# A change to a kernel

A Trainium2 kernel in Tile for eight cores. Each change is traced through the code before it is run; then its result is given, and at the end why.

## The inputs

From the reference program:

~~~python
kernel_name = 'mk_adj_preln_d1_adj_r2_6c73da'
_drawn_inputs = setup_float32
def setup_float32(seed: int=0):
    np.random.seed(seed)
    _w = jnp.asarray
    def _rec_inputs():
        import jax
        import jax.numpy as jnp
        _gk = jax.random.key(0)
        x = -0.0005207 + 1.001 * jax.random.normal(jax.random.fold_in(_gk, 1), (16, 512, 128), jnp.float32)
        _a = jax.random.bernoulli(jax.random.fold_in(_gk, 2), 0.03125, (16, 512, 512))
        _a = jnp.logical_or(_a, jnp.swapaxes(_a, -1, -2))
        _a = jnp.logical_or(_a, jnp.eye(512, dtype=bool))
        _af = _a.astype(jnp.float32)
        _af = _af * jax.random.uniform(jax.random.fold_in(_gk, 3), (16, 512, 512), jnp.float32, 0.05, 1)
        adj = _af
        return (x, adj)
    x, adj = _rec_inputs()
    def _L0_gnn_setup():
        import jax, jax.numpy as jnp
        import numpy as np
        B, N, F = (8, 512, 128)
        OUT, REL = (128, 16)
        NADJ = 7
        key = jax.random.key(0)
        k0, k1, k2, k3, k4 = jax.random.split(key, 5)
        features = jax.random.normal(k0, (B, N, F), dtype=jnp.float32)
        A1 = jax.random.uniform(k1, (B, N, N), dtype=jnp.float32)
        A2 = jax.random.uniform(k2, (B, N, N), dtype=jnp.float32)
        W = jax.random.normal(k3, (NADJ, F + REL, OUT), dtype=jnp.float32) * 0.05
        W_edges = jnp.ones((NADJ, REL), dtype=jnp.float32)
        b = jax.random.uniform(k4, (N, OUT), dtype=jnp.float32, minval=-0.05, maxval=0.05)
        return {'features': features, 'A1': A1, 'A2': A2, 'W': W, 'W_edges': W_edges, 'b': b}
    _L0_gnn_all = _L0_gnn_setup()
    _L0_gnn_in = {k: v for k, v in _L0_gnn_all.items() if k in ('W', 'W_edges', 'b')}
    del _L0_gnn_all
    return {'x': x, 'adj': adj, 'L0_gnn_W': _L0_gnn_in['W'], 'L0_gnn_W_edges': _L0_gnn_in['W_edges'], 'L0_gnn_b': _L0_gnn_in['b']}
def setup_float32(seed=0):
    import zlib
    import numpy as np
    out = dict(_drawn_inputs(seed))
    spreads = {'L0_gnn_W_edges': (1.0, 0.2)}
    factors = {'L0_gnn_b': 8.0}
    for name, (base, spread) in spreads.items():
        noise = np.random.default_rng([zlib.crc32(name.encode()), seed]).standard_normal(out[name].shape)
        drawn = base * np.exp(spread * noise) if base else spread * noise
        out[name] = jnp.asarray(drawn.astype(out[name].dtype))
    for name, factor in factors.items():
        out[name] = (out[name] * factor).astype(out[name].dtype)
    return out
def setup_inputs():
    return {k: jnp.asarray(v).astype(jnp.bfloat16) for k, v in setup_float32(0).items()}
~~~

## The kernel

This version passes the check below.

~~~python
import concourse.bass as bass
from concourse import mybir
from concourse.libnrt import (
    PhysicalAddress,
    get_dma_mask_from_physical,
    logical_to_physical_core_id,
)
F32 = mybir.dt.float32
BF = mybir.dt.bfloat16
ACT = mybir.ActivationFunctionType
ALU = mybir.AluOpType
ENG = mybir.EngineType
CORES = ("core_a", "core_b", "hbm")
ADJ = (0, 1, 3, 4)
EYE = (2, 5, 6)
def input_shard_spec():
    return {"x": (CORES, None, None), "adj": (CORES, None, None)}
def kernel(tc, ins, outs):
    nc = tc.nc
    x, adj, W, We, b = (ins[k] for k in ("x", "adj", "L0_gnn_W", "L0_gnn_W_edges", "L0_gnn_b"))
    out = outs[0]
    NB, N, F, R, T = 2, 512, 128, 7, 4
    from contextlib import ExitStack
    with ExitStack() as st:
        const = st.enter_context(tc.tile_pool(name="const", bufs=1))
        work = st.enter_context(tc.tile_pool(name="work", bufs=2))
        big = st.enter_context(tc.tile_pool(name="big", bufs=1))
        psA = st.enter_context(tc.tile_pool(name="psA", bufs=2, space=bass.MemoryType.PSUM))
        psG = st.enter_context(tc.tile_pool(name="psG", bufs=2, space=bass.MemoryType.PSUM))
        psO = st.enter_context(tc.tile_pool(name="psO", bufs=3, space=bass.MemoryType.PSUM))
        psS = st.enter_context(tc.tile_pool(name="psS", bufs=1, space=bass.MemoryType.PSUM))
        xs = big.tile([128, NB, T, F], BF, name="xs")
        A = [big.tile([128, T, N], BF, name=f"A{i}") for i in range(NB)]
        Wm = const.tile([128, R, 128], BF, name="Wm")
        Wr = const.tile([16, R, 128], BF, name="Wr")
        WeT = const.tile([16, R], BF, name="WeT")
        bs = const.tile([128, T, 128], BF, name="bs")
        nc.sync.dma_start(xs[:], x.rearrange("b (p t) f -> p b t f", t=T))
        nc.scalar.dma_start(Wm[:], W[:, 0:F, :].rearrange("r f o -> f r o"))
        for i in range(NB):
            nc.sync.dma_start(A[i][:], adj[i].rearrange("(p t) m -> p t m", t=T))
        with nc.allow_non_contiguous_dma(reason="tiny"):
            nc.scalar.dma_start(WeT[:], We.rearrange("r d -> d r"))
        nc.scalar.dma_start(Wr[:], W[:, F : F + 16, :].rearrange("r d o -> d r o"))
        nc.scalar.dma_start(bs[:], b.rearrange("(p t) o -> p t o", t=T))
        ident = const.tile([128, 128], BF, name="ident")
        nc.gpsimd.memset(ident[:], 0.0)
        nc.gpsimd.affine_select(
            out=ident[:], in_=ident[:], compare_op=ALU.not_equal, fill=1.0, base=0,
            pattern=[[-1, 128]], channel_multiplier=1,
        )
        ones = const.tile([128, 1], BF, name="ones")
        nc.gpsimd.memset(ones[:], 1.0)
        ccol = const.tile([128, R], F32, name="ccol")
        crow = const.tile([128, 4, 128], BF, name="crow")
        pc = psS.tile([128, 512], F32, name="pc", tag="s")
        for r in range(R):
            nc.tensor.matmul(pc[:, r : r + 1], lhsT=Wr[:, r, :], rhs=WeT[:, r : r + 1], start=True, stop=True)
        nc.vector.tensor_copy(ccol[:], pc[:, 0:R])
        WeB = const.tile([16, 4, 128], BF, name="WeB")
        for k, r in enumerate(ADJ):
            nc.vector.tensor_copy(WeB[:, k, :], WeT[:, r : r + 1].to_broadcast([16, 128]))
        pc2 = psS.tile([128, 512], F32, name="pc2", tag="s")
        for k, r in enumerate(ADJ):
            nc.tensor.matmul(pc2[:, k * 128 : (k + 1) * 128], lhsT=WeB[:, k, :], rhs=Wr[:, r, :], start=True, stop=True)
        nc.vector.tensor_copy(crow[:].rearrange("p k o -> p (k o)"), pc2[:])
        NT = NB * T
        sts = const.tile([128, NT, 6], F32, name="sts")
        for k in range(NT):
            nc.vector.bn_stats(sts[:, k, :], xs[:, k // T, k % T, :])
        mv = const.tile([128, NT, 2], F32, name="mv")
        for k in range(NT):
            nc.vector.bn_aggr(mv[:, k, :], sts[:, k, :])
        rstd = const.tile([128, NT], F32, name="rstd")
        nmr = const.tile([128, NT], F32, name="nmr")
        eps = const.tile([128, 1], F32, name="eps")
        nc.vector.memset(eps[:], 1e-5)
        nc.scalar.activation(rstd[:], mv[:, :, 1], ACT.Sqrt, bias=eps[:], scale=1.0)
        nc.vector.reciprocal(rstd[:], rstd[:])
        nc.vector.scalar_tensor_tensor(nmr[:], mv[:, :, 0], -1.0, rstd[:], op0=ALU.mult, op1=ALU.mult)
        xb = big.tile([128, NB, T, F], BF, name="xb")
        mine = [big.tile([128, T, F], BF, name=f"mine{i}") for i in range(NB)]
        gath = [big.tile([128, 8, T, F], BF, name=f"gath{i}") for i in range(NB)]
        for i in range(NB):
            nc.gpsimd.tensor_tensor(xb[:, i], xs[:, i], bs[:], op=ALU.add)
            h = work.tile([128, T, F], BF, name="h")
            for t in range(T):
                k = i * T + t
                nc.scalar.activation(h[:, t, :], xs[:, i, t, :], ACT.Relu, bias=nmr[:, k : k + 1], scale=rstd[:, k : k + 1])
            AT = work.tile([128, T, N], BF, name="AT")
            for t1 in range(T):
                pt = psA.tile([128, N], BF, name="pt")
                for t in range(T):
                    nc.tensor.transpose(pt[:, t * 128 : (t + 1) * 128], A[i][:, t, t1::4], ident[:])
                nc.vector.tensor_copy(AT[:, t1, :], pt[:])
            ph = psS.tile([128, N], BF, name="ph", tag="s")
            for t in range(T):
                nc.tensor.transpose(ph[:, t * 128 : (t + 1) * 128], h[:, t, :], ident[:])
            hT = work.tile([128, N], BF, name="hT")
            nc.scalar.copy(hT[:], ph[:])
            pr = psS.tile([128, 8], F32, name="pr", tag="s")
            for t1 in range(T):
                for t in range(T):
                    nc.tensor.matmul(pr[:, 4 + t1 : 5 + t1], lhsT=A[i][:, t, t1::4], rhs=ones[:], start=(t == 0), stop=(t == T - 1))
            for t in range(T):
                for t1 in range(T):
                    nc.tensor.matmul(pr[:, t : t + 1], lhsT=AT[:, t1, t * 128 : (t + 1) * 128], rhs=ones[:], start=(t1 == 0), stop=(t1 == T - 1))
            rs = work.tile([128, 8], F32, name="rs")
            nc.vector.tensor_copy(rs[:], pr[:])
            dg = work.tile([128, 8, 128], BF, name="dg")
            for k in range(8):
                nc.gpsimd.tensor_scalar(dg[:, k, :], ident[:], rs[:, k : k + 1], 1.0, op0=ALU.mult, op1=ALU.mult)
            pg2 = psG.tile([128, N], F32, name="pg2", tag="g")
            for t in range(T):
                nc.tensor.matmul(pg2[:], lhsT=h[:, t, :], rhs=A[i][:, t, :], start=(t == 0), stop=(t == T - 1))
            G2 = work.tile([128, T, 128], BF, name="G2")
            nc.scalar.copy(G2[:], pg2[:].rearrange("f (p t) -> f t p", t=T))
            pg1 = psG.tile([128, N], F32, name="pg1", tag="g")
            for t in range(T):
                nc.tensor.matmul(pg1[:], lhsT=h[:, t, :], rhs=AT[:, t, :], start=(t == 0), stop=(t == T - 1))
            G1 = work.tile([128, N], BF, name="G1")
            nc.scalar.copy(G1[:], pg1[:])
            G = {0: G1[:], 1: G1[:], 3: G2[:].rearrange("f t p -> f (t p)"), 4: G2[:].rearrange("f t p -> f (t p)")}
            e = []
            for r in EYE:
                po = psO.tile([128, N], F32, name="po", tag="o")
                nc.tensor.matmul(po[:], lhsT=Wm[:, r, :], rhs=hT[:], start=True, stop=True)
                er = work.tile([128, N], BF, name=f"er{r}")
                nc.scalar.activation(er[:], po[:], ACT.Identity, bias=ccol[:, r : r + 1], scale=1.0)
                e.append(er)
            acc = work.tile([128, N], BF, name="acc0")
            nc.vector.tensor_tensor(acc[:], e[0][:], e[1][:], op=ALU.max)
            acc2 = work.tile([128, N], BF, name="acc1")
            nc.vector.tensor_tensor(acc2[:], acc[:], e[2][:], op=ALU.max)
            acc = acc2
            for k, r in enumerate(ADJ):
                po = psO.tile([128, N], F32, name="po", tag="o")
                nc.tensor.matmul(po[:], lhsT=Wm[:, r, :], rhs=G[r], start=True, stop=False)
                for t in range(T):
                    d = t + (0 if r < 2 else 4)
                    nc.tensor.matmul(po[:, t * 128 : (t + 1) * 128], lhsT=crow[:, k, :], rhs=dg[:, d, :], start=False, stop=(t == T - 1))
                nacc = work.tile([128, N], BF, name=f"nacc{k}")
                nc.vector.tensor_tensor(nacc[:], po[:], acc[:], op=ALU.max)
                acc = nacc
            pf = psS.tile([128, N], BF, name="pf", tag="s")
            for t in range(T):
                nc.tensor.transpose(pf[:, t * 128 : (t + 1) * 128], acc[:, t * 128 : (t + 1) * 128], ident[:])
            nc.vector.tensor_tensor(mine[i][:].rearrange("p t f -> p (t f)"), pf[:], xb[:, i].rearrange("p t f -> p (t f)"), op=ALU.add)
        ov = out.rearrange("(c i) (p t) o -> p c i t o", i=NB, t=T)
        with tc.collective(
            replica_groups=[list(range(8))], shared_outs=[g[:] for g in gath], sems=NB
        ) as cc:
            for arm in tc.SwitchCoreId([ENG.Pool, ENG.SP], n=512):
                rank = arm.logical % 8
                base = arm.logical - rank
                node = arm.node_id_4
                dst = PhysicalAddress.from_phys(
                    logical_to_physical_core_id(base, node, trn_type="TRN2"), node_id=node
                )
                masks = [
                    get_dma_mask_from_physical(
                        logical_to_physical_core_id(base + q, node, trn_type="TRN2"),
                        logical_to_physical_core_id(base, node, trn_type="TRN2"),
                    )
                    for q in range(8)
                ]
                if rank == 0:
                    cc.wait_entry_barrier(synchronizes=[g[:] for g in gath])
                    tot = sum(bin(m).count("1") for m in masks[1:])
                    for i in range(NB):
                        cc.wait_inc(cc.sems[i], tot, acquire=[gath[i][:]])
                        nc.sync.dma_start(ov[:, 0, i], mine[i][:])
                        nc.sync.dma_start(ov[:, 1:, i], gath[i][:, 1:])
                else:
                    for i in range(NB):
                        cc.remote_dma(
                            gath[i][:, rank], mine[i][:], remote_sem=cc.sems[i],
                            pid=dst.pnc, routing_id=dst.rid, dma_engine_mask=masks[rank],
                        )
~~~

## The check

Each version is built for the chip and then run in the instruction-level simulator with its race detector on. The run must end, and the outputs must be finite and agree with the reference within bounds. A version can fail by a data race, a semaphore race, a deadlock, NaN or inf, wrong values, a read of memory that it has not written, or a refusal by the build. The simulator fills memory that was never written with NaN and refuses most reads of bytes that still belong to an earlier tile. Tile gives a tile its slot at its first write; tiles of one tag take their slots in the order in which the code first writes them, while other ready work may be reordered; a deadlock over slots is found when the kernel is built. The race detector takes semaphore waits and drains, with what follows from them, as order. Queue order serves between TensorE's matmuls and transposes, except in the row-tile case below; on another engine it does not order a compute instruction's write after an earlier compute instruction's read, whatever the distance. It also counts as data races, when nothing orders them, two engines on one PSUM bank and 32-partition quadrant, reads included; two matmuls from different row tiles of one tiling mode into one bank and quadrant; and two Pool instructions in which different Q7 cores both read or both write the same 16 partitions, the cores being counted from each operand's start partition. A wait on an engine's compute instruction covers its earlier compute instructions. Most reads of SBUF or PSUM bytes last written under another tensor's name are refused, padding included.

## Change 1, to the kernel above

~~~diff
--- before.py
+++ after.py
@@ -10,6 +10,7 @@
 ACT = mybir.ActivationFunctionType
 ALU = mybir.AluOpType
 ENG = mybir.EngineType
+AX = mybir.AxisListType
 CORES = ("core_a", "core_b", "hbm")
 ADJ = (0, 1, 3, 4)
 EYE = (2, 5, 6)
@@ -20,135 +21,217 @@
     x, adj, W, We, b = (ins[k] for k in ("x", "adj", "L0_gnn_W", "L0_gnn_W_edges", "L0_gnn_b"))
     out = outs[0]
     NB, N, F, R, T = 2, 512, 128, 7, 4
+    H = 2
     from contextlib import ExitStack
     with ExitStack() as st:
         const = st.enter_context(tc.tile_pool(name="const", bufs=1))
         work = st.enter_context(tc.tile_pool(name="work", bufs=2))
         big = st.enter_context(tc.tile_pool(name="big", bufs=1))
-        psA = st.enter_context(tc.tile_pool(name="psA", bufs=2, space=bass.MemoryType.PSUM))
+        psT = st.enter_context(tc.tile_pool(name="psT", bufs=2, space=bass.MemoryType.PSUM))
         psG = st.enter_context(tc.tile_pool(name="psG", bufs=2, space=bass.MemoryType.PSUM))
-        psO = st.enter_context(tc.tile_pool(name="psO", bufs=3, space=bass.MemoryType.PSUM))
-        psS = st.enter_context(tc.tile_pool(name="psS", bufs=1, space=bass.MemoryType.PSUM))
+        psO = st.enter_context(tc.tile_pool(name="psO", bufs=2, space=bass.MemoryType.PSUM))
+        psS = st.enter_context(tc.tile_pool(name="psS", bufs=2, space=bass.MemoryType.PSUM))
         xs = big.tile([128, NB, T, F], BF, name="xs")
         A = [big.tile([128, T, N], BF, name=f"A{i}") for i in range(NB)]
         Wm = const.tile([128, R, 128], BF, name="Wm")
         Wr = const.tile([16, R, 128], BF, name="Wr")
         WeT = const.tile([16, R], BF, name="WeT")
         bs = const.tile([128, T, 128], BF, name="bs")
-        nc.sync.dma_start(xs[:], x.rearrange("b (p t) f -> p b t f", t=T))
-        nc.scalar.dma_start(Wm[:], W[:, 0:F, :].rearrange("r f o -> f r o"))
-        for i in range(NB):
-            nc.sync.dma_start(A[i][:], adj[i].rearrange("(p t) m -> p t m", t=T))
-        with nc.allow_non_contiguous_dma(reason="tiny"):
-            nc.scalar.dma_start(WeT[:], We.rearrange("r d -> d r"))
-        nc.scalar.dma_start(Wr[:], W[:, F : F + 16, :].rearrange("r d o -> d r o"))
-        nc.scalar.dma_start(bs[:], b.rearrange("(p t) o -> p t o", t=T))
+        warm = const.tile([128, N], BF, name="warm")
         ident = const.tile([128, 128], BF, name="ident")
-        nc.gpsimd.memset(ident[:], 0.0)
-        nc.gpsimd.affine_select(
-            out=ident[:], in_=ident[:], compare_op=ALU.not_equal, fill=1.0, base=0,
-            pattern=[[-1, 128]], channel_multiplier=1,
-        )
         ones = const.tile([128, 1], BF, name="ones")
-        nc.gpsimd.memset(ones[:], 1.0)
-        ccol = const.tile([128, R], F32, name="ccol")
-        crow = const.tile([128, 4, 128], BF, name="crow")
-        pc = psS.tile([128, 512], F32, name="pc", tag="s")
-        for r in range(R):
-            nc.tensor.matmul(pc[:, r : r + 1], lhsT=Wr[:, r, :], rhs=WeT[:, r : r + 1], start=True, stop=True)
-        nc.vector.tensor_copy(ccol[:], pc[:, 0:R])
-        WeB = const.tile([16, 4, 128], BF, name="WeB")
-        for k, r in enumerate(ADJ):
-            nc.vector.tensor_copy(WeB[:, k, :], WeT[:, r : r + 1].to_broadcast([16, 128]))
-        pc2 = psS.tile([128, 512], F32, name="pc2", tag="s")
-        for k, r in enumerate(ADJ):
-            nc.tensor.matmul(pc2[:, k * 128 : (k + 1) * 128], lhsT=WeB[:, k, :], rhs=Wr[:, r, :], start=True, stop=True)
-        nc.vector.tensor_copy(crow[:].rearrange("p k o -> p (k o)"), pc2[:])
-        NT = NB * T
-        sts = const.tile([128, NT, 6], F32, name="sts")
-        for k in range(NT):
-            nc.vector.bn_stats(sts[:, k, :], xs[:, k // T, k % T, :])
-        mv = const.tile([128, NT, 2], F32, name="mv")
-        for k in range(NT):
-            nc.vector.bn_aggr(mv[:, k, :], sts[:, k, :])
-        rstd = const.tile([128, NT], F32, name="rstd")
-        nmr = const.tile([128, NT], F32, name="nmr")
-        eps = const.tile([128, 1], F32, name="eps")
-        nc.vector.memset(eps[:], 1e-5)
-        nc.scalar.activation(rstd[:], mv[:, :, 1], ACT.Sqrt, bias=eps[:], scale=1.0)
-        nc.vector.reciprocal(rstd[:], rstd[:])
-        nc.vector.scalar_tensor_tensor(nmr[:], mv[:, :, 0], -1.0, rstd[:], op0=ALU.mult, op1=ALU.mult)
+        rs = [const.tile([128, 128], BF, name=f"rs{i}") for i in range(NB)]
+        WeB = const.tile([16, R, 128], BF, name="WeB")
+        crow = const.tile([128, 512], BF, name="crow")
+        crowE = const.tile([128, 384], BF, name="crowE")
+        cz = const.tile([128, T, 512], BF, name="cz")
+        sts = const.tile([128, NB, T, 6], F32, name="sts")
+        mv = const.tile([128, NB, T, 2], F32, name="mv")
+        rstd = const.tile([128, NB, T], F32, name="rstd")
+        nmr = const.tile([128, NB, T], F32, name="nmr")
         xb = big.tile([128, NB, T, F], BF, name="xb")
-        mine = [big.tile([128, T, F], BF, name=f"mine{i}") for i in range(NB)]
-        gath = [big.tile([128, 8, T, F], BF, name=f"gath{i}") for i in range(NB)]
-        for i in range(NB):
-            nc.gpsimd.tensor_tensor(xb[:, i], xs[:, i], bs[:], op=ALU.add)
-            h = work.tile([128, T, F], BF, name="h")
+        mine = [[big.tile([128, 2, F], BF, name=f"mine{i}{q}") for q in range(H)] for i in range(NB)]
+        gath = [[big.tile([128, 8, 2, F], BF, name=f"gath{i}{q}") for q in range(H)] for i in range(NB)]
+        h = [big.tile([128, T, F], BF, name=f"h{i}") for i in range(NB)]
+        hT = [big.tile([128, N], BF, name=f"hT{i}") for i in range(NB)]
+        AT = [big.tile([128, T, T, 128], BF, name=f"AT{i}") for i in range(NB)]
+        G1 = [big.tile([128, N], BF, name=f"G1{i}") for i in range(NB)]
+        G2 = [big.tile([128, T, 128], BF, name=f"G2{i}") for i in range(NB)]
+        rsT = [big.tile([128, 128], BF, name=f"rsT{i}") for i in range(NB)]
+        ey = [big.tile([128, T, 3, 128], BF, name=f"ey{i}") for i in range(NB)]
+        eyc = [big.tile([128, T, 3, 128], BF, name=f"eyc{i}") for i in range(NB)]
+        em = [big.tile([128, T, 128], BF, name=f"em{i}") for i in range(NB)]
+        em2 = [big.tile([128, T, 128], BF, name=f"em2{i}") for i in range(NB)]
+        am = [[big.tile([128, 2, 128], BF, name=f"am{i}{q}") for q in range(H)] for i in range(NB)]
+        om = [[big.tile([128, 2, 128], BF, name=f"om{i}{q}") for q in range(H)] for i in range(NB)]
+        with tc.manual_schedule(engines={ENG.PE, ENG.DVE, ENG.Activation, ENG.Pool, ENG.SP}):
+            def ld_x(eng, i):
+                eng.dma_start(xs[:, i], x[i].rearrange("(p t) f -> p t f", t=T))
+            def ld_a(eng, i, q):
+                eng.dma_start(A[i][:, 2 * q : 2 * q + 2, :], adj[i].rearrange("(p t) m -> p t m", t=T)[:, 2 * q : 2 * q + 2, :])
+            ld_x(nc.sync, 0)
+            ld_a(nc.scalar, 0, 0)
+            ld_a(nc.sync, 0, 1)
+            ld_x(nc.scalar, 1)
+            nc.scalar.dma_start(Wm[:], W[:, 0:F, :].rearrange("r f o -> f r o"))
+            with nc.allow_non_contiguous_dma(reason="tiny"):
+                nc.sync.dma_start(WeT[:], We.rearrange("r d -> d r"))
+            nc.sync.dma_start(Wr[:], W[:, F : F + 16, :].rearrange("r d o -> d r o"))
+            ld_a(nc.sync, 1, 0)
+            ld_a(nc.sync, 1, 1)
+            nc.sync.dma_start(bs[:], b.rearrange("(p t) o -> p t o", t=T))
+            nc.vector.memset(warm[:], 0.0)
+            nc.gpsimd.memset(ident[:], 0.0)
+            nc.gpsimd.affine_select(
+                out=ident[:], in_=ident[:], compare_op=ALU.not_equal, fill=1.0, base=0,
+                pattern=[[-1, 128]], channel_multiplier=1,
+            )
+            nc.gpsimd.memset(ones[:], 1.0)
+            for i in range(NB):
+                nc.gpsimd.memset(rs[i][:], 0.0)
+            pw = psS.tile([128, 512], F32, name="pw", tag="s")
+            for _ in range(8):
+                nc.tensor.matmul(pw[:], lhsT=warm[:, 0:128], rhs=warm[:], start=True, stop=True)
+            def stats(i):
+                for t in range(T):
+                    nc.vector.bn_stats(sts[:, i, t, :], xs[:, i, t, :])
+                for t in range(T):
+                    nc.vector.bn_aggr(mv[:, i, t, :], sts[:, i, t, :])
+                nc.gpsimd.tensor_scalar(rstd[:, i, :], mv[:, i, :, 1], 1e-5, -0.5, op0=ALU.add, op1=ALU.pow)
+                nc.vector.scalar_tensor_tensor(nmr[:, i, :], mv[:, i, :, 0], -1.0, rstd[:, i, :], op0=ALU.mult, op1=ALU.mult)
+            def norm(i):
+                for t in range(T):
+                    nc.scalar.activation(h[i][:, t, :], xs[:, i, t, :], ACT.Relu, bias=nmr[:, i, t : t + 1], scale=rstd[:, i, t : t + 1])
+            pts = {}
+            def at_pe(i, q):
+                pt = psT.tile([128, T, 2, 128], BF, name="pt")
+                for t1 in range(T):
+                    for t in range(2):
+                        nc.tensor.transpose(pt[:, t1, t, :], A[i][:, 2 * q + t, t1::4], ident[:])
+                pts[i, q] = pt
+            def at_ev(i, q):
+                nc.vector.tensor_copy(AT[i][:, :, 2 * q : 2 * q + 2, :], pts[i, q][:])
+            prs = {}
+            def rs_pe(i):
+                pr = psS.tile([128, 8], F32, name="pr", tag="s")
+                prs[i] = pr
+                for t1 in range(T):
+                    for t in range(T):
+                        nc.tensor.matmul(pr[:, 4 + t1 : 5 + t1], lhsT=A[i][:, t, t1::4], rhs=ones[:], start=(t == 0), stop=(t == T - 1))
+                for t in range(T):
+                    for t1 in range(T):
+                        nc.tensor.matmul(pr[:, t : t + 1], lhsT=AT[i][:, t1, t, :], rhs=ones[:], start=(t1 == 0), stop=(t1 == T - 1))
+            def rs_ev(i):
+                nc.vector.tensor_copy(rs[i][:, 0:8], prs[i][:])
+            def rst_pe(i):
+                pq = psS.tile([128, 128], BF, name="pq", tag="s")
+                nc.tensor.transpose(pq[:], rs[i][:], ident[:])
+                nc.scalar.copy(rsT[i][:], pq[:])
+            def ht_pe(i):
+                ph = psS.tile([128, N], BF, name="ph", tag="s")
+                for t in range(T):
+                    nc.tensor.transpose(ph[:, t * 128 : (t + 1) * 128], h[i][:, t, :], ident[:])
+                nc.scalar.copy(hT[i][:], ph[:])
+            def g2_pe(i):
+                pg = psG.tile([128, N], F32, name="pg", tag="g")
+                for t in range(T):
+                    nc.tensor.matmul(pg[:], lhsT=h[i][:, t, :], rhs=A[i][:, t, :], start=(t == 0), stop=(t == T - 1))
+                nc.scalar.copy(G2[i][:], pg[:].rearrange("f (p t) -> f t p", t=T))
+            def g1_pe(i):
+                pg = psG.tile([128, N], F32, name="pg", tag="g")
+                for t in range(T):
+                    nc.tensor.matmul(pg[:], lhsT=h[i][:, t, :], rhs=AT[i][:, t].rearrange("j t p -> j (t p)"), start=(t == 0), stop=(t == T - 1))
+                nc.scalar.copy(G1[i][:], pg[:])
+            def eye(i, t):
+                pe = psS.tile([128, 384], F32, name="pe", tag="s")
+                nc.tensor.matmul(pe[:, 0:128], lhsT=hT[i][:, t * 128 : (t + 1) * 128], rhs=Wm[:, 2, :], start=True, stop=True)
+                nc.tensor.matmul(pe[:, 128:384], lhsT=hT[i][:, t * 128 : (t + 1) * 128], rhs=Wm[:, 5:7, :].rearrange("f r o -> f (r o)"), start=True, stop=True)
+                nc.scalar.copy(ey[i][:, t], pe[:].rearrange("p (r o) -> p r o", r=3))
+            def eye_c(i):
+                for q in range(H):
+                    nc.gpsimd.tensor_tensor(
+                        eyc[i][:, 2 * q : 2 * q + 2].rearrange("p t r o -> p t (r o)"),
+                        ey[i][:, 2 * q : 2 * q + 2].rearrange("p t r o -> p t (r o)"),
+                        crowE[:].unsqueeze(1).to_broadcast([128, 2, 384]), op=ALU.add,
+                    )
+            def eye_max(i):
+                nc.vector.tensor_tensor(em[i][:], eyc[i][:, :, 0, :], eyc[i][:, :, 1, :], op=ALU.max)
+                nc.vector.tensor_tensor(em2[i][:], em[i][:], eyc[i][:, :, 2, :], op=ALU.max)
+            def adj_t(i, t):
+                po = psO.tile([128, 4, 128], F32, name="po")
+                nc.tensor.matmul(po[:].rearrange("p r o -> p (r o)"), lhsT=rsT[i][:], rhs=cz[:, t, :], start=True, stop=False)
+                nc.tensor.matmul(po[:, 0:2, :].rearrange("p r o -> p (r o)"), lhsT=G1[i][:, t * 128 : (t + 1) * 128], rhs=Wm[:, 0:2, :].rearrange("f r o -> f (r o)"), start=False, stop=True)
+                nc.tensor.matmul(po[:, 2:4, :].rearrange("p r o -> p (r o)"), lhsT=G2[i][:, t, :], rhs=Wm[:, 3:5, :].rearrange("f r o -> f (r o)"), start=False, stop=True)
+                nc.vector.tensor_reduce(am[i][t // 2][:, t % 2, :], po[:].rearrange("p r o -> p o r"), axis=AX.X, op=ALU.max)
+            def fin(i, q):
+                nc.vector.tensor_tensor(om[i][q][:], am[i][q][:], em2[i][:, 2 * q : 2 * q + 2, :], op=ALU.max)
+                nc.vector.tensor_tensor(mine[i][q][:], om[i][q][:], xb[:, i, 2 * q : 2 * q + 2, :], op=ALU.add)
+            stats(0)
+            norm(0)
+            at_pe(0, 0)
+            at_ev(0, 0)
+            at_pe(0, 1)
+            at_ev(0, 1)
+            for r in range(R):
+                nc.gpsimd.tensor_copy(WeB[:, r, :], WeT[:, r : r + 1].to_broadcast([16, 128]))
+            pc2 = psG.tile([128, 512], F32, name="pc2", tag="g")
+            for k, r in enumerate(ADJ):
+                nc.tensor.matmul(pc2[:, k * 128 : (k + 1) * 128], lhsT=WeB[:, r, :], rhs=Wr[:, r, :], start=True, stop=True)
+            nc.scalar.copy(crow[:], pc2[:])
+            pc3 = psG.tile([128, 384], F32, name="pc3", tag="g")
+            for k, r in enumerate(EYE):
+                nc.tensor.matmul(pc3[:, k * 128 : (k + 1) * 128], lhsT=WeB[:, r, :], rhs=Wr[:, r, :], start=True, stop=True)
+            nc.scalar.copy(crowE[:], pc3[:])
+            nc.gpsimd.affine_select(
+                out=cz[:].rearrange("p t (s o) -> p t s o", s=2),
+                in_=crow[:].rearrange("p (s o) -> p s o", s=2).unsqueeze(1).to_broadcast([128, T, 2, 256]),
+                compare_op=ALU.is_equal, fill=0.0, base=0,
+                pattern=[[-1, T], [-4, 2], [0, 256]], channel_multiplier=1,
+            )
+            stats(1)
+            ht_pe(0)
+            g2_pe(0)
+            g1_pe(0)
+            rs_pe(0)
+            rs_ev(0)
             for t in range(T):
-                k = i * T + t
-                nc.scalar.activation(h[:, t, :], xs[:, i, t, :], ACT.Relu, bias=nmr[:, k : k + 1], scale=rstd[:, k : k + 1])
-            AT = work.tile([128, T, N], BF, name="AT")
-            for t1 in range(T):
-                pt = psA.tile([128, N], BF, name="pt")
-                for t in range(T):
-                    nc.tensor.transpose(pt[:, t * 128 : (t + 1) * 128], A[i][:, t, t1::4], ident[:])
-                nc.vector.tensor_copy(AT[:, t1, :], pt[:])
-            ph = psS.tile([128, N], BF, name="ph", tag="s")
+                eye(0, t)
+            rst_pe(0)
+            nc.gpsimd.tensor_tensor(xb[:, 0], xs[:, 0], bs[:], op=ALU.add)
+            eye_c(0)
+            at_pe(1, 0)
+            at_ev(1, 0)
+            at_pe(1, 1)
+            at_ev(1, 1)
+            norm(1)
+            adj_t(0, 0)
+            adj_t(0, 1)
+            eye_max(0)
+            fin(0, 0)
+            ht_pe(1)
+            g2_pe(1)
+            adj_t(0, 2)
+            adj_t(0, 3)
+            fin(0, 1)
+            g1_pe(1)
+            rs_pe(1)
+            rs_ev(1)
             for t in range(T):
-                nc.tensor.transpose(ph[:, t * 128 : (t + 1) * 128], h[:, t, :], ident[:])
-            hT = work.tile([128, N], BF, name="hT")
-            nc.scalar.copy(hT[:], ph[:])
-            pr = psS.tile([128, 8], F32, name="pr", tag="s")
-            for t1 in range(T):
-                for t in range(T):
-                    nc.tensor.matmul(pr[:, 4 + t1 : 5 + t1], lhsT=A[i][:, t, t1::4], rhs=ones[:], start=(t == 0), stop=(t == T - 1))
-            for t in range(T):
-                for t1 in range(T):
-                    nc.tensor.matmul(pr[:, t : t + 1], lhsT=AT[:, t1, t * 128 : (t + 1) * 128], rhs=ones[:], start=(t1 == 0), stop=(t1 == T - 1))
-            rs = work.tile([128, 8], F32, name="rs")
-            nc.vector.tensor_copy(rs[:], pr[:])
-            dg = work.tile([128, 8, 128], BF, name="dg")
-            for k in range(8):
-                nc.gpsimd.tensor_scalar(dg[:, k, :], ident[:], rs[:, k : k + 1], 1.0, op0=ALU.mult, op1=ALU.mult)
-            pg2 = psG.tile([128, N], F32, name="pg2", tag="g")
-            for t in range(T):
-                nc.tensor.matmul(pg2[:], lhsT=h[:, t, :], rhs=A[i][:, t, :], start=(t == 0), stop=(t == T - 1))
-            G2 = work.tile([128, T, 128], BF, name="G2")
-            nc.scalar.copy(G2[:], pg2[:].rearrange("f (p t) -> f t p", t=T))
-            pg1 = psG.tile([128, N], F32, name="pg1", tag="g")
-            for t in range(T):
-                nc.tensor.matmul(pg1[:], lhsT=h[:, t, :], rhs=AT[:, t, :], start=(t == 0), stop=(t == T - 1))
-            G1 = work.tile([128, N], BF, name="G1")
-            nc.scalar.copy(G1[:], pg1[:])
-            G = {0: G1[:], 1: G1[:], 3: G2[:].rearrange("f t p -> f (t p)"), 4: G2[:].rearrange("f t p -> f (t p)")}
-            e = []
-            for r in EYE:
-                po = psO.tile([128, N], F32, name="po", tag="o")
-                nc.tensor.matmul(po[:], lhsT=Wm[:, r, :], rhs=hT[:], start=True, stop=True)
-                er = work.tile([128, N], BF, name=f"er{r}")
-                nc.scalar.activation(er[:], po[:], ACT.Identity, bias=ccol[:, r : r + 1], scale=1.0)
-                e.append(er)
-            acc = work.tile([128, N], BF, name="acc0")
-            nc.vector.tensor_tensor(acc[:], e[0][:], e[1][:], op=ALU.max)
-            acc2 = work.tile([128, N], BF, name="acc1")
-            nc.vector.tensor_tensor(acc2[:], acc[:], e[2][:], op=ALU.max)
-            acc = acc2
-            for k, r in enumerate(ADJ):
-                po = psO.tile([128, N], F32, name="po", tag="o")
-                nc.tensor.matmul(po[:], lhsT=Wm[:, r, :], rhs=G[r], start=True, stop=False)
-                for t in range(T):
-                    d = t + (0 if r < 2 else 4)
-                    nc.tensor.matmul(po[:, t * 128 : (t + 1) * 128], lhsT=crow[:, k, :], rhs=dg[:, d, :], start=False, stop=(t == T - 1))
-                nacc = work.tile([128, N], BF, name=f"nacc{k}")
-                nc.vector.tensor_tensor(nacc[:], po[:], acc[:], op=ALU.max)
-                acc = nacc
-            pf = psS.tile([128, N], BF, name="pf", tag="s")
-            for t in range(T):
-                nc.tensor.transpose(pf[:, t * 128 : (t + 1) * 128], acc[:, t * 128 : (t + 1) * 128], ident[:])
-            nc.vector.tensor_tensor(mine[i][:].rearrange("p t f -> p (t f)"), pf[:], xb[:, i].rearrange("p t f -> p (t f)"), op=ALU.add)
-        ov = out.rearrange("(c i) (p t) o -> p c i t o", i=NB, t=T)
+                eye(1, t)
+            rst_pe(1)
+            nc.gpsimd.tensor_tensor(xb[:, 1], xs[:, 1], bs[:], op=ALU.add)
+            eye_c(1)
+            adj_t(1, 0)
+            adj_t(1, 1)
+            eye_max(1)
+            fin(1, 0)
+            adj_t(1, 2)
+            adj_t(1, 3)
+            fin(1, 1)
+        ov = out.rearrange("(c i) (p q t) o -> c i q p t o", i=NB, q=H, t=2)
+        PIECES = [(i, q) for i in range(NB) for q in range(H)]
         with tc.collective(
-            replica_groups=[list(range(8))], shared_outs=[g[:] for g in gath], sems=NB
+            replica_groups=[list(range(8))], shared_outs=[gath[i][q][:] for i, q in PIECES], sems=len(PIECES)
         ) as cc:
             for arm in tc.SwitchCoreId([ENG.Pool, ENG.SP], n=512):
                 rank = arm.logical % 8
@@ -165,15 +248,15 @@
                     for q in range(8)
                 ]
                 if rank == 0:
-                    cc.wait_entry_barrier(synchronizes=[g[:] for g in gath])
+                    cc.wait_entry_barrier(synchronizes=[gath[i][q][:] for i, q in PIECES])
                     tot = sum(bin(m).count("1") for m in masks[1:])
-                    for i in range(NB):
-                        cc.wait_inc(cc.sems[i], tot, acquire=[gath[i][:]])
-                        nc.sync.dma_start(ov[:, 0, i], mine[i][:])
-                        nc.sync.dma_start(ov[:, 1:, i], gath[i][:, 1:])
+                    for k, (i, q) in enumerate(PIECES):
+                        cc.wait_inc(cc.sems[k], tot, acquire=[gath[i][q][:]])
+                        nc.sync.dma_start(ov[0, i, q], mine[i][q][:])
+                        nc.sync.dma_start(ov[1:, i, q].rearrange("c p t o -> p c t o"), gath[i][q][:, 1:])
                 else:
-                    for i in range(NB):
+                    for k, (i, q) in enumerate(PIECES):
                         cc.remote_dma(
-                            gath[i][:, rank], mine[i][:], remote_sem=cc.sems[i],
+                            gath[i][q][:, rank], mine[i][q][:], remote_sem=cc.sems[k],
                             pid=dst.pnc, routing_id=dst.rid, dma_engine_mask=masks[rank],
                         )
~~~

### Trace

1. Hunks in order.
 - `AX` and `H = 2` are added.
 - Pools: psA/psG/psO/psS with 2/2/3/1 buffers become psT/psG/psO/psS with 2/2/2/2.
 - Loads: x and adj are split over the sync and scalar queues.
 - Work tiles become per-batch tiles in `big`. New: `warm`, `rsT`, `crowE`, `cz`, `ey`, `eyc`, `em`, `em2`, `am`, `om`; `rs` becomes a per-batch tile in `const`.
 - The body moves under `tc.manual_schedule` with a written order. Sqrt plus reciprocal becomes a Pool pow. The diagonal matmuls become one matmul against `cz`. The output is node-major, with a max reduce over four relations.
 - The collective has 4 pieces, 4 semaphores, and `gath` of [128,8,2,F].

2. PSUM space. `pt` is 4*2*128*2 = 2048 bytes, `po` 4*128*4 = 2048, `pc2` and `pg` 2048, `pe` 1536, with `pr` and `pq` padded to one bank. Total 2+2+2+2 = 8 banks, exactly the eight that exist. Each tile has its own bank, so two engines meet in one only through a tracked tile.

3. Is there a cycle in the fixed orders?
 - Pool: ident, ones, rs memsets, rstd0, WeB, cz, rstd1, xb0, eyc0, xb1, eyc1.
 - DVE: warm, stats0, nmr0, at_ev(0,0), at_ev(0,1), stats1, nmr1, rs_ev(0), at_ev(1,*), two reduces, eye_max(0), fin(0,0), and so on.
 - ACT: norm0, crow, crowE, hT0, G2, G1, four ey, rsT0, norm1, then batch 1.
 - PE: warm-up, at_pe(0,*), pc2, pc3, ht, g2, g1, rs, eyes, rst, at_pe(1,*), adj.
 The longest chain is nmr1 on rstd1, behind cz, on crow, on pc2, on WeB, on the WeT load. pc2 sits behind at_pe(0,1), which takes the second `pt` slot and needs no evacuation. The chain ends at loads.

4. Slots of tag "s". pw is slot 0 and has no reader, so it frees after its matmuls; ph0 is slot 1. pr0 takes pw's slot, and the first pe waits for the hT0 copy, which on ACT has only norm0, crow and crowE ahead. The second pe waits for `rs_ev(0)` on DVE, directly behind nmr1. The middle pe tiles wait on earlier ey copies; pq waits on one too. The last use, `rst_pe(1)`, follows the same shape. Tag "g": pc2, pc3, pg2, pg1 are each freed by an ACT copy written earlier. Tag "po": adj_t(0,2) waits for the reduce of adj_t(0,0), which DVE issues before `eye_max(0)`. eye_max(0) needs eyc0, on ey and crowE, both before. No cycle is found.

5. Transposes. `pt[:, t1, t, :]` takes `A[i][:, 2*q+t, t1::4]`, giving AT[j, t1, 2q+t, p] = A[4p+2q+t, 4j+t1]. For q=0 the copy fills t 0 and 1, for q=1 t 2 and 3, so all of AT is written before g1 and rs read it. The old AT held the same value at column t*128+p. `AT[i][:, t]` flattens to 512 columns, so G1 keeps column t*128+p. G2 is the same `f (p t) -> f t p` view as before.

6. Do the row-sum terms survive the new form? pr columns 0..3 are row sums and 4..7 column sums, as before. rs columns 8..127 are zeroed by Pool before `rs_ev`, so the transpose reads no unwritten byte, and rsT rows 8..127 are zero. The select value is p - t - 4s, and the input is kept where that is 0. For t=0, row 0 keeps columns 0:256 and row 4 keeps 256:512. For t=3, rows 3 and 7. Product at node p: rs[p,t]*c for relations 0 and 1, rs[p,4+t]*c for relations 3 and 4, matching the old `d = t + (0 if r < 2 else 4)`. crow has every partition equal because WeB broadcasts each WeT column over 128 stationary columns.

7. Accumulation in `po`. The first matmul has start over all 512 columns and sets every bit. The next two write columns 0:256 and 256:512 with start=False, so both add. The Trainium skill's PSUM page says the last-matmul flag has no effect on the bits, so the early stop=True does no harm. In `pe` the second start clears the bits of the bank but not the data in 0:128, whose group is already finished. pr runs its groups one after another: same answer.

8. Relations. ADJ maps to Wm 0:2 and 3:5; EYE to Wm 2 and 5:7, and pc3 is filled in order 2,5,6. `eyc` adds crowE over [128,2,384] in two Pool instructions covering t 0..1 and 2..3. All Pool operands start at partition 0, so the cores match partition for partition. The eye constant is now rounded to bf16, and ey is rounded before the addition: a few parts in a thousand, comparable with the rounding the bf16 accumulators and adj constants already had.

9. Normalization. `(var + 1e-5) ** -0.5` replaces Sqrt and reciprocal; nmr is -mean*rstd as before. Variance plus 1e-5 is positive, so no NaN follows from pow. The Trainium skill does not say which ALU functions Pool lacks; no printed line makes it illegal. Pool touches only SBUF here: mv, WeT, crow, ey, crowE, xs and bs among others. No PSUM tile is a Pool operand.

10. Could the bf16 output of `tensor_reduce` be refused? It is a max, which selects rather than sums, so the accumulation concern does not apply. PSUM input has shape [128,128,4] with strides 1 and 128; output is [128,128] in SBUF. Every ACT and DVE operation has at most one PSUM input; `fin` reads only SBUF.

11. Waits removed with the old blocks: mine's old PSUM read is replaced by SBUF reads of om and xb. Cross-engine dependencies, such as Pool rstd to ACT norm, are Tile tiles written before their readers, so they receive semaphores. The per-batch buffers are written once, so few write-after-read edges remain outside PSUM.

12. Collective. `(p q t)` with q=2, t=2 gives node 4p+2q+t, and mine[i][q] holds t 2q and 2q+1. ov[0,i,q] is [128,2,128]; the other view is [128,7,2,128], equal to `gath[i][q][:, 1:]`. Each remote write fills `[:, rank]`, ranks 1..7. Semaphore k belongs to piece k on both sides and is waited at `tot` for its seven senders, so no other piece can meet that wait. Barrier and shared_outs list all four gath tiles.

13. Forecast. No certain fault emerges. The riskiest new access is the cz matmul against the mostly zero rsT; `nc.gpsimd.memset(rs[i][:], 0.0)` and the affine_select over all of cz close it. Remaining doubt is the builder's view of Pool pow and the four-dimensional broadcast select. A pass is expected.

Verdict before the run: it passes the check (chance of passing: 83 in 100).

### Result

The version was refused by the build.

~~~text
AssertionError: tensor_scalar on nc.gpsimd: op0=add and op1=pow must each be one of bypass, add, subtract, mult, max, min, is_equal, is_gt, is_ge, is_le, is_lt, the Pool engine's TENSOR_SCALAR op set (neuron-cc: NCC_IXCG966 "Instruction engine check failed (Pool)"; a bit-vector op pair is a Vector-engine-only form there, NCC_IBIR766). not_equal and the bit-vector ops run on nc.vector.tensor_scalar; divide, pow, mod and abs_max on neither engine's tensor_scalar
~~~

## Trying a fix

The build refuses a `tensor_scalar` on `nc.gpsimd` whose pair is `op0=add` and `op1=pow`. The only such line is the one the change put in `stats(i)`: `nc.gpsimd.tensor_scalar(rstd[:, i, :], mv[:, i, :, 1], 1e-5, -0.5, op0=ALU.add, op1=ALU.pow)`. The message's list contains `add` but not `pow`, and it adds that `pow` runs on neither engine's `tensor_scalar`, so moving the line to `nc.vector` would not help. Both calls of `stats` use this one line; no other `pow` is printed. The repair has to supply 1/sqrt(variance + 1e-5) by other instructions. The kernel before the change did so with a Sqrt activation, biased by an `eps` tile, and `nc.vector.reciprocal`; these are taken per batch inside `stats`, leaving the written order otherwise unchanged.

~~~diff
--- before.py
+++ after.py
@@ -50,4 +50,5 @@
         rstd = const.tile([128, NB, T], F32, name="rstd")
         nmr = const.tile([128, NB, T], F32, name="nmr")
+        eps = const.tile([128, 1], F32, name="eps")
         xb = big.tile([128, NB, T, F], BF, name="xb")
         mine = [[big.tile([128, 2, F], BF, name=f"mine{i}{q}") for q in range(H)] for i in range(NB)]
@@ -82,4 +83,5 @@
             nc.sync.dma_start(bs[:], b.rearrange("(p t) o -> p t o", t=T))
             nc.vector.memset(warm[:], 0.0)
+            nc.vector.memset(eps[:], 1e-5)
             nc.gpsimd.memset(ident[:], 0.0)
             nc.gpsimd.affine_select(
@@ -98,5 +100,6 @@
                 for t in range(T):
                     nc.vector.bn_aggr(mv[:, i, t, :], sts[:, i, t, :])
-                nc.gpsimd.tensor_scalar(rstd[:, i, :], mv[:, i, :, 1], 1e-5, -0.5, op0=ALU.add, op1=ALU.pow)
+                nc.scalar.activation(rstd[:, i, :], mv[:, i, :, 1], ACT.Sqrt, bias=eps[:], scale=1.0)
+                nc.vector.reciprocal(rstd[:, i, :], rstd[:, i, :])
                 nc.vector.scalar_tensor_tensor(nmr[:, i, :], mv[:, i, :, 0], -1.0, rstd[:, i, :], op0=ALU.mult, op1=ALU.mult)
             def norm(i):
~~~

Sqrt with an `eps` bias and the in-place reciprocal were accepted before the change. The new order has one notable wait: `nmr` of batch 1 on DVE now waits for a Sqrt on ACT behind the `crow` and `crowE` copies. Those need only `WeB`, loads and `at_pe(0, 1)`, so no cycle forms. `eps` costs four bytes per partition. The first refusal came at build, so a later fault, such as the broadcast select or the split accumulation in `po`, may still show. Chance of passing: 77 in 100.

The patched version stopped with an error in the simulator.

~~~text
concourse.bass_interp.WorkerFailure: Worker process crashed during simulation: 1 (exit code 1), 2 (exit code 1), 3 (exit code 1), 4 (exit code 1), 5 (exit code 1), 6 (exit code 1), 7 (exit code 1), 8 (exit code 1)
Worker 1 raised RuntimeError: I-369: start=False matmul into po_366 outside an open accumulation group in that PSUM bank (none started, already stopped, or the data belongs to another group): missing start=True?
(The other workers' errors are in this exception's `raised`, and on stderr.)
~~~

### A second try, on top of the first

The first fault is gone: the build accepts `stats`, and the simulator now shows a second fault that the refusal hid. Matmul `I-369` writes `po_366` with `start=False` while no accumulation group is open in that bank. In `adj_t`, the `cz` matmul opens the group over all 512 columns with `stop=False`. The `G1` matmul adds to columns 0:256 but carries `stop=True`, which closes the group for the bank. The `G2` matmul then comes with `start=False` for columns 256:512 and finds it already stopped. Step 7 took that early stop for harmless. The repair has to keep one group open until its last matmul, so the `G1` matmul gets `stop=False`; a `start=True` on `G2` would lose the `cz` term. The kernel before the change also stopped only at `t == T - 1`.

~~~diff
--- before.py
+++ after.py
@@ -164,5 +164,5 @@
                 po = psO.tile([128, 4, 128], F32, name="po")
                 nc.tensor.matmul(po[:].rearrange("p r o -> p (r o)"), lhsT=rsT[i][:], rhs=cz[:, t, :], start=True, stop=False)
-                nc.tensor.matmul(po[:, 0:2, :].rearrange("p r o -> p (r o)"), lhsT=G1[i][:, t * 128 : (t + 1) * 128], rhs=Wm[:, 0:2, :].rearrange("f r o -> f (r o)"), start=False, stop=True)
+                nc.tensor.matmul(po[:, 0:2, :].rearrange("p r o -> p (r o)"), lhsT=G1[i][:, t * 128 : (t + 1) * 128], rhs=Wm[:, 0:2, :].rearrange("f r o -> f (r o)"), start=False, stop=False)
                 nc.tensor.matmul(po[:, 2:4, :].rearrange("p r o -> p (r o)"), lhsT=G2[i][:, t, :], rhs=Wm[:, 3:5, :].rearrange("f r o -> f (r o)"), start=False, stop=True)
                 nc.vector.tensor_reduce(am[i][t // 2][:, t % 2, :], po[:].rearrange("p r o -> p o r"), axis=AX.X, op=ALU.max)
~~~

With the group open, the `G2` matmul adds to the `cz` term as intended, and its `stop=True` closes the group before the reduce reads `po`. This is the form that passed before the change: one full-width start, partial-width additions, one stop at the end. The other groups in `pe`, `pr` and `pc3` each start and stop themselves. What remains is unseen: the race detector over the rest of the run, the collective and the bf16 bounds. Chance of passing: 84 in 100.

The patched version passed the check.

The pass confirms both repairs, with the Sqrt form accepted and the group in `po` open until its `G2` matmul; the patched version was not run on a chip. The first repair removes the refused instruction. The second only quiets the check: on trn2 the `stop` flag changes nothing, so both forms of `adj_t` compute the same sums there. It gives up the one-instruction Pool power, so `rstd` now passes through ACT and DVE. "Those need only" is too narrow: batch 0's Sqrt and `norm(0)` also stand ahead on ACT. "Four bytes" is the data of `eps`, before padding.

## Why change 1 failed

The build's own op set for `tensor_scalar` decides the case, for each op of the pair. Before the change the Pool call in `dg` used `ALU.mult` twice, and the power was made of a Sqrt and a reciprocal.

The second fault has another rule: for matmuls that, like these in `adj_t`, write all 128 partitions, the simulator keeps one open accumulation group per PSUM bank, and such a matmul's `stop=True` closes it, even over part of the columns. The old loop stopped only on its last matmul. On trn2, by the Trainium skill's PSUM page, the flag for the last matmul changes no bits.

On a chip. The build refuses this version, so no program exists and nothing reaches a chip.

The trace in hindsight. Step 9 went wrong. It reached the exact line and closed it with "no printed line makes it illegal", treating the lack of a listed ban as permission. Positive variance and SBUF operands do not establish that the engine takes the op. Step 13 named "the builder's view of Pool pow" as remaining doubt, yet still forecast a pass. The diff held a cue: the Pool `tensor_scalar` before it used only `mult`, so `pow` was new on that engine.

Step 7 missed the second fault. Its hardware argument holds, but "the early stop=True does no harm" does not carry over to the check, whose simulator tracks groups by `start` and `stop`. The cue was the old `stop=(t == T - 1)` on partial-width matmuls into one bank.

Step 11 says that the per-batch buffers are written once, but columns 0:8 of each `rs[i]` are written twice, by the Pool memset and then by `rs_ev`; Tile orders the two writes, so no fault follows.

The bank count of step 2 and the `cz` rows of step 6 stand. The chain of step 3 describes the failing version: in the patched version batch 1's `nmr` waits for a Sqrt on ACT behind the `crow` and `crowE` copies, no longer for a Pool power behind `cz`.

To carry over. When a change moves arithmetic onto Pool's `tensor_scalar`, check each of `op0` and `op1` against that instruction's permitted set: `pow` is refused on both `nc.gpsimd` and `nc.vector`, and a ScalarE Sqrt followed by a DVE reciprocal passes. When several matmuls share one accumulation group in a bank, set `stop=True` on the last of them alone, even where the flag has no effect on the hardware bits.
